# Vision transformer layer: patch embedding, attention, gated feed-forward, for 32 images

A Trainium2 kernel in raw Bass, and a series of changes to it. Each change is traced through the code, then its result is given.

The 32 images are taken in 11 groups of up to three, 114 token rows each, and the feed-forward part runs on chunks of up to two groups with six hidden tiles each. Every engine has its own hand-written stream, software-pipelined in slots: in slot `s` group `s + 2` is embedded, group `s + 1` has its queries and keys normalised, group `s` is scored, and groups `s - 1` and `s - 2` are attended and prepared for the feed-forward part. Slots 0 to 4 are unrolled, a `Fori` loop runs the following pairs of slots, and a written-out tail finishes the last groups. SBUF buffers and PSUM banks are reused from group to group, and counting semaphores with explicit `wait_ge` values are what orders the engines.

## The inputs

The reference program's inputs, by name, type and shape:

~~~text
x: float32 [32, 3, 96, 96]
cls_tok: float32 [1, 1, 256]
L0_tok_W: float32 [768, 256]
L0_tok_b: float32 [256]
L0_tok_cls_token: float32 [1, 1, 256]
L0_tok_pos_emb: float32 [37, 256]
L0_attn_qkv_w: float32 [768, 256]
L0_attn_qkv_b: float32 [768]
L0_attn_o_w: float32 [256, 256]
L0_attn_o_b: float32 [256]
L0_attn_q_norm_w: float32 [16]
L0_attn_q_norm_b: float32 [16]
L0_attn_k_norm_w: float32 [16]
L0_attn_k_norm_b: float32 [16]
L0_ffn_w_gate: int32 [768, 256]
L0_ffn_w_up: int32 [768, 256]
L0_ffn_w_down: int32 [256, 768]
~~~

## The kernel

This version passes the check below. Parts that the changes do not touch are left out, as marked.

~~~python
from contextlib import ExitStack
import concourse.bass as bass
from concourse import mybir
from concourse.alu_op_type import AluOpType as ALU
ACT = mybir.ActivationFunctionType
F32 = mybir.dt.float32
F16 = mybir.dt.float16
I32 = mybir.dt.int32
AX = mybir.AxisListType
P = 128
BANK = 512
IMAGES, CH, SIDE, PATCH = 32, 3, 96, 16
GRID = SIDE // PATCH
EMB = 256
KE = EMB // P
TOK = GRID * GRID + 2
TABLE = TOK + 2
FEAT = CH * PATCH * PATCH
KF = FEAT // P
HALF = PATCH // 2
GI = 3
GT = GI * TOK
NG = -(-IMAGES // GI)
LAST_ROWS = (IMAGES - GI * (NG - 1)) * TOK
XIMG = 16
XROWS = XIMG * GRID
XTILES = IMAGES // XIMG
HEADS, HD = 16, 16
QKV = 3 * EMB
SIDE_HEADS = P // TOK
CH_HEADS = P // HD
BLOCKS = GI * KE * SIDE_HEADS
SB = 2
PAIR = 2 * TOK
NPAIR = HEADS // 2
PT_IM = NPAIR * TOK
HID = 768
MT = HID // P
RING = 3
TAIL_RING = 4
CG = 2
NCH = -(-NG // CG)
LN_EPS = 1e-5
RSQRT_MAGIC = float(0x5F3759DF)
NEWTON_TURNS = 3
FFN_SLOT = 3
NEWTON_OPS = 3 * NEWTON_TURNS + 1
QUANT = 1.0 / 127.0
XSCALE = 2.0 ** 11
HSCALE = 2.0 ** -3
# ... lines 51 to 64 left out
def positive(n):
    return not isinstance(n, int) or n > 0
def vit_kernel(nc, x, cls_tok, w_emb, b_emb, cls_token, pos_emb, qkv_w, qkv_b, o_w, o_b,
               qn_w, qn_b, kn_w, kn_b, w_gate, w_up, w_down, out):
    with ExitStack() as ctx:
        def sb(name, shape, dt=F32):
            return ctx.enter_context(nc.sbuf_tensor(name, shape, dt))
        def sem(name):
            return ctx.enter_context(nc.semaphore(name))
# ... lines 74 to 139 left out
        def bank(name):
            return ctx.enter_context(nc.psum_tensor(name, [P, BANK], F32))
        score_ps = ctx.enter_context(nc.psum_tensor("score_ps", [P, SB, BANK], F32))
        spare_ps = ctx.enter_context(nc.psum_tensor("spare_ps", [P, 2, BANK], F32))
# ... lines 144 to 166 left out
        v2_free, o_done, x2t_done = sem("v2_free"), sem("o_done"), sem("x2t_done")
        h_ready, stats1_done, mv1_done, ve1_done = sem("h_ready"), sem("stats1_done"), sem("mv1_done"), sem("ve1_done")
        rstd1_done, xn1_done = sem("rstd1_done"), sem("xn1_done")
        res_ready, x1t_evac = sem("res_ready"), sem("x1t_evac")
        qk_ready, v_ready, sq_done, ss_done = sem("qk_ready"), sem("v_ready"), sem("sq_done"), sem("ss_done")
        newton_done = sem("newton_done")
        ve_qk_done, rstd_qk_done, qkn_done, qkt_evac = sem("ve_qk_done"), sem("rstd_qk_done"), sem("qkn_done"), sem("qkt_evac")
        max_done, sub_done, exp_done, sum_done = sem("max_done"), sem("sub_done"), sem("exp_done"), sem("sum_done")
        rsum_done, probs_ready, pt_evac, ot_evac = sem("rsum_done"), sem("probs_ready"), sem("pt_evac"), sem("ot_evac")
        h2_kept = sem("h2_kept")
        h2_ready, stats2_done, mv2_done, ve2_done = sem("h2_ready"), sem("stats2_done"), sem("mv2_done"), sem("ve2_done")
        rstd2_done, xn2_done, x2hi_done, x2lo_done = sem("rstd2_done"), sem("xn2_done"), sem("x2hi_done"), sem("x2lo_done")
        w16_ready, fwt_done, fwt_evac = sem("w16_ready"), sem("fwt_done"), sem("fwt_evac")
        gu_free, gu_done, tanh_done, gated_done = sem("gu_free"), sem("gu_done"), sem("tanh_done"), sem("gated_done")
        hhi_done, hlo_done, down_done = sem("hhi_done"), sem("hlo_done"), sem("down_done")
        acc_free, y_stored = sem("acc_free"), sem("y_stored")
        out_rows = out.rearrange("b t e -> (b t) e")
        FW_SETS = MT * KE
        FW_BATCH = 4
        QKT_EVACS = 2 * SIDE_HEADS
        PT_SPLIT = PT_IM + GT
        ACT_CUTS = 4
        XT_WP = 3
        XT_BATCHES = KF * (GRID // XT_WP)
        W_BATCHES = (QKV // P) * KE // 4 + KE * KE // 4
        AHEAD = 2
        LOOP_SLOT = FFN_SLOT + 2
        steady = (NG - AHEAD - LOOP_SLOT) // 2
        assert LOOP_SLOT + 2 * steady == NG - AHEAD and NCH * CG == NG + 1
        g0, g1, g2 = (Group(0, n) for n in range(3))
        g7, g8, g9, g10 = (Group(0, NG - n) for n in (4, 3, 2, 1))
        c2, c3, c4, c5 = (Chunk(0, FFN_SLOT + 2 * (NCH - n)) for n in (4, 3, 2, 1))
        def tail_tile(c, m):
            return c.n * MT + m - (c3.n * MT + MT // 2) if isinstance(c.n, int) else -1
        def in_tail(c, m):
            return tail_tile(c, m) >= 0
        def ring(c, m):
            return tail_tile(c, m) % TAIL_RING if in_tail(c, m) else m % RING
        def gu_bank(c, m):
            return (emb_ps, gu_ps, score_ps[:, 1], ptq_ps0)[tail_tile(c, m) % TAIL_RING] if in_tail(c, m) else gu_ps
        def x2_bank(g):
            return ptq_ps1 if isinstance(g.n, int) and g.n >= g9.n else out_ps
        def acc_bank(c):
            return score_ps[:, 0] if in_tail(c, 0) and c.n == c5.n else acc_ps
        def x_bank(n):
            return x_banks[n % len(x_banks)]
        def x_bank_free(eng, n):
# ... lines 214 to 216 left out
            elif used >= 0:
                eng.wait_ge(xt_evac_dve if used % 2 else xt_evac_act, used // 2 + 1)
        FIRST_XS = LOOP_SLOT + AHEAD
        def embedded_from_xpt(g):
            return isinstance(g.n, int) and g.n < FIRST_XS
        def xs_turns(g):
            return g.turn - (FIRST_XS + (g.buf - FIRST_XS) % 2) // 2 + 1
        def ffn_batches(w):
            return range(w * FW_SETS // FW_BATCH, (w + 1) * FW_SETS // FW_BATCH)
        def slots(eng, run_slot):
            for s in range(LOOP_SLOT):
                run_slot(0, s)
            with eng.Fori(0, steady) as i:
                run_slot(i, LOOP_SLOT)
                run_slot(i, LOOP_SLOT + 1)
# ... lines 232 to 238 left out
        PIECES = 5
        def kh_slots(j):
            second = SIDE_HEADS + (j + 1) % SIDE_HEADS
            return slice(j, second + 1, second - j)
        def half_patches(t, f):
            return xrow[0:XROWS, t, f // 2, (f % 2) * HALF:(f % 2 + 1) * HALF]
        def xcut_at(f):
            return xcut[0:XROWS, f // 2, f % 2].rearrange("p w (a b) -> p a w b", b=PATCH)
        def emb_bank(g):
            return out_ps if isinstance(g.n, int) and g.n in (1, 2) else emb_ps
        def x_turned(n):
            return x_bank(n)[:, 0:XT_WP * XROWS].rearrange("p (wp b hp) -> p wp b hp", wp=XT_WP, b=XIMG)
# ... lines 251 to 256 left out
        def _(sp):
            x_dram = x.rearrange("b c (hp p1) w -> b hp c (p1 w)", p1=PATCH)
            xrow_flat = xrow.rearrange("p t c a w b -> p t c (a w b)")
            def load_x(t):
                for c in range(CH):
                    sp.dma_start(xrow_flat[0:XROWS, t, c], x_dram[t * XIMG:(t + 1) * XIMG, :, c]).then_inc(x_loaded[t][c], 16)
# ... lines 263 to 290 left out
            def slot(i, s):
                move_v(Group(i, s + 1))
# ... lines 293 to 295 left out
            for c in range(NCH):
                sp.wait_ge(acc_free, c + 2)
                for g in range(c * CG, min((c + 1) * CG, NG)):
                    rows = GT if g < NG - 1 else LAST_ROWS
                    sp.dma_start(out_rows[g * GT:g * GT + rows], h2[0:rows, g]).then_inc(y_stored, 16)
            sp.wait_ge(y_stored, 16 * NG)
        @block.gpsimd
        def _(pool):
            nc.gpsimd.memset(ident[:], 0.0).then_inc(ident_zero, 1)
            pool.wait_ge(ident_zero, 1)
            nc.gpsimd.affine_select(out=ident[:], in_=ident[:], compare_op=ALU.not_equal, fill=1.0, base=0,
                                    pattern=[[-1, P]], channel_multiplier=1).then_inc(ident_ready, 1)
            nc.gpsimd.memset(row_sel[:], 0.0).then_inc(sel_zero, 1)
            images = [[0, GI], [1, TOK]]
            pool.wait_ge(sel_zero, 1)
            nc.gpsimd.affine_select(out=row_sel[:], in_=row_sel[:], compare_op=ALU.not_equal, fill=1.0, base=0,
                                    pattern=images, channel_multiplier=-1).then_inc(sel_zero, 1)
            pool.wait_ge(sel_zero, 2)
            nc.gpsimd.affine_select(out=row_sel[:], in_=row_sel[:], compare_op=ALU.not_equal, fill=1.0, base=-1 - P * TOK,
                                    pattern=images, channel_multiplier=P).then_inc(sel_zero, 1)
            pool.wait_ge(sel_zero, 3)
            nc.gpsimd.affine_select(out=row_sel[:], in_=row_sel[:], compare_op=ALU.is_gt, fill=1.0, base=2 + P * (TOK + 1),
                                    pattern=[[0, GI], [-1, TOK]], channel_multiplier=-P).then_inc(sel_ready, 1)
            nc.gpsimd.memset(xpt[:, :, IMAGES:(NG + 1) * GI, :], 0.0)
            nc.gpsimd.memset(xpt[:, :, 0:IMAGES, 0:2], 0.0).then_inc(xpt_zeroed, 1)
            nc.gpsimd.memset(mhalf[:], -0.5).then_inc(mhalf_ready, 1)
            for b in range(2):
                nc.gpsimd.memset(v2[:, b], 0.0).then_inc(v2_free, 1)
            pool.wait_ge(wo_loaded, 16)
            for t in range(KE):
                for dst, src in pair_order(wo_pairs[:, t], wo_raw[:, t]):
                    nc.gpsimd.tensor_copy(dst, src).then_inc(wo_ordered, 1)
            pool.wait_ge(rows_loaded, 16 * 2)
            pool.wait_ge(mhalf_ready, 1)
            def residual(g):
                if not g.real:
                    return
                pool.wait_ge(h_ready, g.n + 1)
                nc.gpsimd.tensor_tensor(h2[0:GT, g.n], h_emb[0:GT, g.buf], bo[0:GT], ALU.add).then_inc(res_ready, 1)
            def rstd_of_tokens(g):
                if not g.real:
                    return
                pool.wait_ge(ve1_done, g.n + 1)
                nc.gpsimd.tensor_tensor(rstd1[0:GT, g.buf:g.buf + 1], ve1[0:GT, g.buf:g.buf + 1],
                                        mhalf[0:GT], ALU.pow).then_inc(rstd1_done, 1)
            def rstd_of_residual(g):
                if not g.real:
                    return
                pool.wait_ge(ve2_done, g.n + 1)
                nc.gpsimd.tensor_tensor(rstd2[0:GT], ve2[0:GT], mhalf[0:GT], ALU.pow).then_inc(rstd2_done, 1)
            def keep_residual(g):
                if not g.real:
                    return
                pool.wait_ge(h2_ready, g.n + 1)
                nc.gpsimd.tensor_copy(h2[0:GT, g.n], hcur[0:GT]).then_inc(h2_kept, 1)
            def norm_qk(g):
                if not g.real:
                    return
                pool.wait_ge(rstd_qk_done, g.n + 1)
                view = qk[0:GT, g.buf].rearrange("p (h d) -> p h d", d=HD)
                nc.gpsimd.tensor_tensor(view, view, rstd_qk[0:GT, g.buf].unsqueeze(2).to_broadcast([GT, 2 * HEADS, HD]),
                                        ALU.mult).then_inc(qkn_done, 1)
            def norm_probs(g):
                if not g.real:
                    return
                pool.wait_ge(rsum_done, g.n + 1)
                view = prob[0:GT, g.buf]
                nc.gpsimd.tensor_tensor(view, view, rsum[0:GT, g.buf].unsqueeze(2).to_broadcast([GT, BLOCKS, TOK]),
                                        ALU.mult).then_inc(probs_ready, 1)
            def low_hidden(c, m):
                if not c.real:
                    return
                n, T = c.n * MT + m, CG * GT
                pool.wait_ge(hhi_done, n + 1)
                nc.gpsimd.tensor_tensor(hlo[:, ring(c, m), 0:T], hf[:, ring(c, m), 0:T], hhi[:, ring(c, m), 0:T], ALU.subtract).then_inc(hlo_done, 1)
            def slot(i, s):
                c, first = Chunk(i, s), s % 2 == 1
                rstd_of_tokens(Group(i, s + 2))
                residual(Group(i, s + 2))
                if not first:
                    low_hidden(c, 3)
                norm_qk(Group(i, s + 1))
                if first:
                    low_hidden(c, 0)
                    norm_probs(Group(i, s))
                    low_hidden(c, 1)
                    rstd_of_residual(Group(i, s - 1))
                    keep_residual(Group(i, s - 1))
                    low_hidden(c, 2)
                else:
                    low_hidden(c, 4)
                    norm_probs(Group(i, s))
                    low_hidden(c, 5)
                    rstd_of_residual(Group(i, s - 1))
                    keep_residual(Group(i, s - 1))
            for g in (g0, g1):
                rstd_of_tokens(g)
                residual(g)
            for f in range(ACT_CUTS, KF):
                pool.wait_ge(x_loaded[1][f // 2], 16)
                pool.wait_ge(xt_done, 2 * (f + 1))
                nc.gpsimd.tensor_copy(xcut_at(f), half_patches(1, f)).then_inc(xcut_pool_ready, 1)
            norm_qk(g0)
            slots(pool, slot)
            norm_qk(g10)
            low_hidden(c3, 0)
            norm_probs(g9)
            low_hidden(c3, 1)
            rstd_of_residual(g8)
            keep_residual(g8)
            low_hidden(c3, 2)
            low_hidden(c3, 3)
            norm_probs(g10)
            low_hidden(c3, 4)
            rstd_of_residual(g9)
            low_hidden(c3, 5)
            keep_residual(g9)
            rstd_of_residual(g10)
            low_hidden(c4, 0)
            low_hidden(c4, 1)
            keep_residual(g10)
            for m in range(2, MT):
                low_hidden(c4, m)
            for m in range(c5.tiles):
                low_hidden(c5, m)
        @block.tensor
        def _(pe):
            pe.wait_ge(ident_ready, 1)
            def turn_x(t):
                for f in range(KF):
                    if t == 0 or f < ACT_CUTS:
                        pe.wait_ge(xcut_ready[t], f + 1)
                    else:
                        pe.wait_ge(xcut_pool_ready, f + 1 - ACT_CUTS)
                    for w0 in range(0, GRID, XT_WP):
# ... lines 431 to 452 left out
            def embed(g):
# ... lines 454 to 465 left out
                for f in range(KF):
                    features = xpt[:, f, g.n * GI:(g.n + 1) * GI].rearrange("p b t -> p (b t)") if embedded_from_xpt(g) else xs[:, g.buf, f]
                    mm = pe.matmul(emb_bank(g)[0:GT, 0:EMB], features, wemb[:, f // 2, f % 2], start=(f == 0), stop=(f == KF - 1))
                mm.then_inc(emb_done, 1)
            def turn_xn1(g):
                if not g.real:
                    return
                pe.wait_ge(xn1_done, g.n + 1)
                if emb_bank(g) is not emb_ps and positive(g.n - 1):
                    pe.wait_ge(qkt_evac, QKT_EVACS * (g.n - 1))
                for k in range(KE):
                    mm = pe.transpose(emb_ps[:, k * GT:(k + 1) * GT], xn1[0:GT, g.buf, k * P:(k + 1) * P], ident[0:GT, 0:GT])
                mm.then_inc(x1t_done, 1)
            def project_qk(g):
                if not g.real:
                    return
                pe.wait_ge(x1t_evac, g.n + 1)
                if positive(g.n - 2):
                    pe.wait_ge(pt_evac, 2 * (g.n - 2))
                elif g.n == 2:
                    pe.wait_ge(wt_evac, W_BATCHES)
                for k in range(KE):
                    mm = pe.matmul(ptq_ps0[0:GT], x1t[:, g.buf, k], wqkv[:, k, 0:2 * EMB], start=(k == 0), stop=(k == KE - 1))
                mm.then_inc(qk_done, 1)
            def project_v(g):
                if not g.real:
                    return
                for k in range(KE):
                    mm = pe.matmul(ptq_ps1[0:GT, 0:EMB], x1t[:, g.buf, k], wqkv[:, k, 2 * EMB:QKV], start=(k == 0), stop=(k == KE - 1))
                mm.then_inc(v_done, 1)
            def turn_qk(g):
                if not g.real:
                    return
                pe.wait_ge(qkn_done, g.n + 1)
                if g.real and (not isinstance(g.n, int) or g.n + 1 < NG):
                    pe.wait_ge(x1t_evac, g.n + 2)
                for k in range(2 * KE):
                    mm = pe.transpose(emb_ps[:, k * GT:(k + 1) * GT], qk[0:GT, g.buf, k * P:(k + 1) * P], ident[0:GT, 0:GT])
                mm.then_inc(qkt_done, 1)
            def scores(g):
                if not g.real:
                    return
                pe.wait_ge(qkt_evac, QKT_EVACS * (g.n + 1))
                if positive(g.n):
                    pe.wait_ge(sub_done, g.n)
                for a in range(KE):
                    for im in range(GI):
                        bank, at = divmod((im * KE + a) * SIDE_HEADS, BLOCKS // SB)
                        mm = pe.matmul(score_ps[0:GT, bank, at * TOK:(at + SIDE_HEADS) * TOK],
                                       qh[:, a, im].rearrange("p i q -> p (i q)"),
                                       kh[:, a * SIDE_HEADS:(a + 1) * SIDE_HEADS, im * TOK:(im + 1) * TOK], start=True, stop=True)
                mm.then_inc(scores_done, 1)
            def turn_probs(g):
# ... lines 519 to 521 left out
                if not isinstance(g.n, int) or g.n + 2 < NG:
                    pe.wait_ge(qk_ready, g.n + 3)
                    pe.wait_ge(v_ready, g.n + 3)
                for w in range(BLOCKS // 2):
# ... lines 526 to 534 left out
            def attend(g):
                if not g.real:
                    return
                pe.wait_ge(pt_evac, 2 * (g.n + 1))
                pe.wait_ge(v_moved[g.buf], 16 * 2 * GI * (g.turn + 1))
                if positive(g.n):
                    if not isinstance(g.n, int) or g.n < NG - 1:
                        pe.wait_ge(x2lo_done, g.n)
                    else:
                        pe.wait_ge(h2_ready, g.n)
                for a in range(KE):
                    for im in range(GI):
                        for c in range(NPAIR // KE):
                            at = im * PT_IM + (a * (NPAIR // KE) + c) * TOK
                            mm = pe.matmul(out_ps[c * 32:(c + 1) * 32, a * GT + im * TOK:a * GT + (im + 1) * TOK],
                                           v2[:, g.buf, im, :, a * (NPAIR // KE) + c],
                                           pt[:, at:at + TOK], start=True, stop=True)
                mm.then_inc(v2_free, 1)
            def project_out(g):
# ... lines 554 to 558 left out
                mm.then_inc(o_done, 1)
            def turn_xn2(g):
                if not g.real:
                    return
                pe.wait_ge(xn2_done, g.n + 1)
                if x2_bank(g) is not out_ps:
                    pe.wait_ge(pt_evac, 2 * NG)
                    pe.wait_ge(x2lo_done, g9.n)
                for k in range(KE):
                    mm = pe.transpose(x2_bank(g)[:, k * GT:(k + 1) * GT], xn2[0:GT, k * P:(k + 1) * P], ident[0:GT, 0:GT])
                mm.then_inc(x2t_done, 1)
            def gate_up(c, m):
                if not c.real:
                    return
                T = CG * GT
                if m == 0:
                    pe.wait_ge(x2lo_done, c.n * CG + c.groups)
                n, bank = c.n * MT + m, gu_bank(c, m)
                if not in_tail(c, m):
                    pe.wait_ge(gu_free, n + 1)
                elif tail_tile(c, m) < TAIL_RING:
                    first_use = [(qkt_evac, QKT_EVACS * NG),
                                 (gu_free, n),
                                 (sub_done, NG),
                                 (pt_evac, 2 * NG)]
                    pe.wait_ge(*first_use[tail_tile(c, m)])
                else:
                    pe.wait_ge(gu_free, n + 2 - TAIL_RING)
                for u, w in enumerate((wgt, wut)):
                    for q in range(c.folds):
                        cols, t = T // c.folds, m * c.folds + q
                        for k in range(KE):
                            for part in (x2hi, x2lo):
                                mm = pe.matmul(bank[:, u * T + q * cols:u * T + (q + 1) * cols], w[:, k, t * P:(t + 1) * P],
                                               part[:, k, bass.ds(c.n * T, cols)],
                                               start=(k == 0 and part is x2hi), stop=(k == KE - 1 and part is x2lo))
                mm.then_inc(gu_done, 1)
            def down(c, m):
                if not c.real:
                    return
                pe.wait_ge(hhi_done, c.n * MT + m + 1)
                pe.wait_ge(hlo_done, c.n * MT + m + 1)
                if m == 0 and acc_bank(c) is acc_ps:
                    pe.wait_ge(acc_free, c.n + 1)
                for q in range(CG):
                    group, t = (q, m) if c.folds == 1 else (0, m * c.folds + q)
                    for part in (hhi, hlo):
                        mm = pe.matmul(acc_bank(c)[0:GT, group * EMB:(group + 1) * EMB], part[:, ring(c, m), q * GT:(q + 1) * GT], wdt[:, t],
                                       start=(m == 0 and q == 0 and part is hhi), stop=(t == MT - 1 and part is hlo), skip_group_check=True)
                mm.then_inc(down_done, 1)
            def slot(i, s):
                c, first = Chunk(i, s), s % 2 == 1
                if s > 0:
                    embed(Group(i, s + 2))
                if first:
                    down(Chunk(i, s - 2), 5)
                if not first:
                    down(c, 1)
                    gate_up(c, 3)
                    down(c, 2)
                turn_xn2(Group(i, s - 2))
                turn_probs(Group(i, s - 1))
                scores(Group(i, s))
                if 0 <= s < 3:
                    turn_ffn_weights(ffn_batches(s))
                if first:
                    gate_up(c, 0)
                else:
                    down(c, 3)
                    gate_up(c, 4)
                turn_xn1(Group(i, s + 2))
                attend(Group(i, s - 1))
                turn_qk(Group(i, s + 1))
                project_qk(Group(i, s + 2))
                gate_up(c, 1 if first else 5)
                project_v(Group(i, s + 2))
                down(c, 0 if first else 4)
                project_out(Group(i, s - 1))
                if first:
                    gate_up(c, 2)
            def turn_ffn_weights(batches):
                pe.wait_ge(ident16_ready, 1)
                pe.wait_ge(w16_ready, 3)
                for b in batches:
                    if b == 0:
                        pe.wait_ge(xt_evac_act, (XTILES - 1) * XT_BATCHES + XT_BATCHES // 2)
                    if b >= 2:
                        pe.wait_ge(fwt_evac, b - 1)
                    for q in range(FW_BATCH):
                        w, n = divmod(b * FW_BATCH + q, FW_SETS)
                        src = w16[:, w, n * P:(n + 1) * P]
                        mm = pe.transpose(spare_ps[:, b % 2].bitcast(F16)[:, q * P:(q + 1) * P], src, ident16[:])
                    mm.then_inc(fwt_done, 1)
            embed(g0)
            pe.wait_ge(tok_added, 1)
            embed(g1)
            turn_xn1(g0)
            pe.wait_ge(wt_evac, 4)
            pe.wait_ge(qkv_w_centred, KE)
            project_qk(g0)
            project_v(g0)
            turn_xn1(g1)
            embed(g2)
            pe.wait_ge(qk_ready, 1)
            pe.wait_ge(v_ready, 1)
            project_qk(g1)
            project_v(g1)
            turn_x(1)
            pe.wait_ge(wo_ordered, KE * PIECES)
            pe.wait_ge(qk_ready, 2)
            pe.wait_ge(v_ready, 2)
            turn_weights(wo_pairs, KE, KE, 4)
            turn_qk(g0)
            slots(pe, slot)
            scores(g9)
            turn_xn2(g7)
            down(c2, 5)
            turn_probs(g8)
            gate_up(c3, 0)
            attend(g8)
            turn_qk(g10)
            gate_up(c3, 1)
            project_out(g8)
            down(c3, 0)
            gate_up(c3, 2)
            scores(g10)
            down(c3, 1)
            gate_up(c3, 3)
            turn_probs(g9)
            turn_xn2(g8)
            down(c3, 2)
            gate_up(c3, 4)
            attend(g9)
            down(c3, 3)
            project_out(g9)
            gate_up(c3, 5)
            turn_probs(g10)
            down(c3, 4)
            turn_xn2(g9)
            attend(g10)
            down(c3, 5)
            project_out(g10)
            gate_up(c4, 0)
            gate_up(c4, 1)
            gate_up(c4, 2)
            gate_up(c4, 3)
            turn_xn2(g10)
            down(c4, 0)
            gate_up(c4, 4)
# ... lines 708 to 716 left out
        def _(act):
# ... lines 718 to 780 left out
            def evac_qt(g, copies):
                if not g.real:
                    return
                for c in copies:
                    act.wait_ge(qkt_done, g.n + 1)
                    nc.scalar.activation(qh[:, :, :, c], emb_ps[:, 0:KE * GT].rearrange("p (a i t) -> p a i t", a=KE, i=GI),
                                         ACT.Identity, bias=qln[:, 2, c:c + 1], scale=qln[:, 1, c:c + 1]).then_inc(qkt_evac, 1)
            def squares(g):
                if not g.real:
                    return
                act.wait_ge(qk_ready, g.n + 1)
                if positive(g.n):
                    act.wait_ge(ss_done, g.n)
                nc.scalar.activation(sq[0:GT], qk[0:GT, g.buf], ACT.Square).then_inc(sq_done, 1)
            def high_x2(g):
                if not g.real:
# ... lines 797 to 799 left out
            def tanh_gate(c, m):
                if not c.real:
                    return
                T = CG * GT
                act.wait_ge(gu_done, c.n * MT + m + 1)
                nc.scalar.activation(th[:, ring(c, m), 0:T], gu_bank(c, m)[:, 0:T], ACT.Tanh, scale=0.5 * QUANT / XSCALE).then_inc(tanh_done, 1)
            def high_hidden(c, m):
                if not c.real:
                    return
                T = CG * GT
# ... lines 810 to 907 left out
        def _(dve):
# ... lines 909 to 927 left out
            for k in range(KE):
                dve.wait_ge(means_done, KE + k)
                nc.vector.tensor_scalar(wmean[:, k], wmean[:, k], 1.0 / HD, None, ALU.mult).then_inc(means_done, 1)
                dve.wait_ge(means_done, KE + k + 1)
                view = wqkv[:, k, 0:2 * EMB].rearrange("p (h d) -> p h d", d=HD)
                nc.vector.tensor_tensor(view, view, wmean[:, k].unsqueeze(2).to_broadcast([P, 2 * HEADS, HD]), ALU.subtract).then_inc(qkv_w_centred, 1)
            dve.wait_ge(tok_added, 1)
            def centre_bias():
                dve.wait_ge(rows_loaded, 16 * 2)
                bview = bqkv[0:GT, 0:2 * EMB].rearrange("p (h d) -> p h d", d=HD)
                nc.vector.tensor_reduce(bmean[0:GT], bview, AX.X, ALU.add).then_inc(bmeans_done, 1)
                dve.wait_ge(bmeans_done, 1)
                nc.vector.tensor_scalar(bmean[0:GT], bmean[0:GT], 1.0 / HD, None, ALU.mult).then_inc(bmeans_done, 1)
                dve.wait_ge(bmeans_done, 2)
                nc.vector.tensor_tensor(bview, bview, bmean[0:GT].unsqueeze(2).to_broadcast([GT, 2 * HEADS, HD]), ALU.subtract).then_inc(qkv_w_centred, 1)
                dve.wait_ge(qkv_w_centred, KE + 1)
            def pair_v_bias():
                for to, of in pair_order(bv[0:GT], bqkv[0:GT, 2 * EMB:QKV]):
                    nc.vector.tensor_copy(to, of).then_inc(bv_ready, 1)
                dve.wait_ge(bv_ready, PIECES)
            def place_ln_params():
                dve.wait_ge(cols_loaded, 16 * 4)
                dve.wait_ge(par_ready, 4)
                for side, ln in enumerate((qln, kln)):
                    for n in range(2):
                        nc.vector.tensor_scalar(ln[:, 1 + n], ln[:, 0], lnp[:, 2 * side + n:2 * side + n + 1], None, ALU.mult).then_inc(qln_ready, 1)
            def shift_scores(g):
                if not g.real:
                    return
                view = score_ps[0:GT, :, 0:BLOCKS // SB * TOK].rearrange("p j (b k) -> p j b k", k=TOK)
                largest = smax[0:GT, g.buf].rearrange("p (j b) -> p j b", j=SB)
                dve.wait_ge(scores_done, g.n + 1)
                nc.vector.tensor_reduce(largest, view, AX.X, ALU.max).then_inc(max_done, 1)
                dve.wait_ge(max_done, g.n + 1)
                if positive(g.n - 1):
                    dve.wait_ge(pt_done, 2 * (g.n - 1))
                nc.vector.tensor_tensor(prob[0:GT, g.buf].rearrange("p (j b) k -> p j b k", j=SB), view,
                                        largest.unsqueeze(3).to_broadcast([GT, SB, BLOCKS // SB, TOK]),
                                        ALU.subtract).then_inc(sub_done, 1)
            def embed_tokens(g):
                if not g.real:
                    return
                dve.wait_ge(emb_done, g.n + 1)
                if positive(g.n - 1):
                    dve.wait_ge(res_ready, g.n - 1)
                nc.vector.tensor_tensor(h_emb[0:GT, g.buf], emb_bank(g)[0:GT, 0:EMB], tok_add[0:GT], ALU.add).then_inc(h_ready, 1)
                dve.wait_ge(h_ready, g.n + 1)
                nc.vector.bn_stats(stats1[0:GT, g.buf], h_emb[0:GT, g.buf]).then_inc(stats1_done, 1)
# ... lines 976 to 988 left out
            def norm_tokens(g):
                if not g.real:
                    return
                dve.wait_ge(rstd1_done, g.n + 1)
                if positive(g.n - 1):
                    dve.wait_ge(x1t_done, g.n - 1)
                nc.vector.tensor_scalar(xn1[0:GT, g.buf], h_emb[0:GT, g.buf], mv1[0:GT, g.buf, 0:1], rstd1[0:GT, g.buf:g.buf + 1],
                                        ALU.subtract, ALU.mult).then_inc(xn1_done, 1)
            def add_attention(g):
                if not g.real:
# ... lines 999 to 1006 left out
            def residual_variance(g):
# ... lines 1008 to 1010 left out
                dve.wait_ge(mv2_done, g.n + 1)
                nc.vector.tensor_scalar(ve2[0:GT], mv2[0:GT, 1:2], LN_EPS, XSCALE ** -2, ALU.add, ALU.mult).then_inc(ve2_done, 1)
            def norm_residual(g):
                if not g.real:
                    return
                dve.wait_ge(rstd2_done, g.n + 1)
                nc.vector.tensor_scalar(xn2[0:GT], hcur[0:GT], mv2[0:GT, 0:1], rstd2[0:GT], ALU.subtract, ALU.mult).then_inc(xn2_done, 1)
            def bias_qk(g):
                if not g.real:
                    return
                dve.wait_ge(qk_done, g.n + 1)
                if positive(g.n - 1):
                    dve.wait_ge(qkt_done, g.n - 1)
                nc.vector.tensor_tensor(qk[0:GT, g.buf], ptq_ps0[0:GT], bqkv[0:GT, 0:2 * EMB], ALU.add).then_inc(qk_ready, 1)
            def bias_v(g):
                if not g.real:
                    return
                dve.wait_ge(v_done, g.n + 1)
                if positive(g.turn):
                    dve.wait_ge(v_moved[g.buf], 16 * 2 * GI * g.turn)
                nc.vector.tensor_tensor(vt[0:GT, g.buf].rearrange("p q d c -> p q c d"), ptq_ps1[0:GT, 0:EMB].rearrange("p (c q d) -> p q c d", q=2, d=HD),
                                        bv[0:GT].rearrange("p (c q d) -> p q c d", q=2, d=HD), ALU.add).then_inc(v_ready, 1)
            def sum_squares(g):
                if not g.real:
                    return
                dve.wait_ge(sq_done, g.n + 1)
                nc.vector.tensor_reduce(ss[0:GT, g.buf], sq[0:GT].rearrange("p (h d) -> p h d", d=HD), AX.X, ALU.add).then_inc(ss_done, 1)
            def variance_qk(g):
                if not g.real:
                    return
                dve.wait_ge(ss_done, g.n + 1)
                nc.vector.tensor_scalar(ve_qk[0:GT], ss[0:GT, g.buf], 1.0 / HD, LN_EPS, ALU.mult, ALU.add).then_inc(ve_qk_done, 1)
            def guess_rstd(g):
                if not g.real:
                    return
                y, half = rstd_qk[0:GT, g.buf], newton[0:GT]
                dve.wait_ge(ve_qk_done, g.n + 1)
                if positive(g.n - 1):
                    dve.wait_ge(qkn_done, g.n - 1)
                nc.vector.tensor_scalar(half.bitcast(I32), ve_qk[0:GT].bitcast(I32), 1, None, ALU.arith_shift_right).then_inc(newton_done, 1)
                dve.wait_ge(newton_done, g.n * NEWTON_OPS + 1)
                nc.vector.tensor_scalar(y.bitcast(I32), half.bitcast(I32), -1.0, RSQRT_MAGIC, ALU.mult, ALU.add).then_inc(newton_done, 1)
            def newton_turn(g, t):
                if not g.real:
                    return
                y, half = rstd_qk[0:GT, g.buf], newton[0:GT]
                count = g.n * NEWTON_OPS + 3 * t + 2
                dve.wait_ge(newton_done, count)
                nc.vector.scalar_tensor_tensor(out=half, in0=y, scalar=-0.5, in1=y, op0=ALU.mult, op1=ALU.mult).then_inc(newton_done, 1)
                dve.wait_ge(newton_done, count + 1)
                nc.vector.tensor_tensor(half, half, ve_qk[0:GT], ALU.mult).then_inc(newton_done, 1)
                dve.wait_ge(newton_done, count + 2)
                nc.vector.scalar_tensor_tensor(out=y, in0=half, scalar=1.5, in1=y, op0=ALU.add, op1=ALU.mult)\
                    .then_inc(newton_done if t < NEWTON_TURNS - 1 else rstd_qk_done, 1)
            def low_x2(g):
                if not g.real:
                    return
                dve.wait_ge(x2hi_done, g.n + 1)
                nc.vector.tensor_tensor(x2lo[:, :, bass.ds(g.n * GT, GT)], x2_bank(g)[:, 0:KE * GT].rearrange("p (k t) -> p k t", k=KE),
                                        x2hi[:, :, bass.ds(g.n * GT, GT)], ALU.subtract).then_inc(x2lo_done, 1)
            def hidden(c, m):
                if not c.real:
                    return
                n, T = c.n * MT + m, CG * GT
                dve.wait_ge(tanh_done, n + 1)
                nc.vector.scalar_tensor_tensor(out=th[:, ring(c, m), 0:T], in0=th[:, ring(c, m), 0:T], scalar=1.0, in1=gu_bank(c, m)[:, 0:T],
                                               op0=ALU.add, op1=ALU.mult).then_inc(gated_done, 1)
                dve.wait_ge(gated_done, n + 1)
                nc.vector.scalar_tensor_tensor(out=hf[:, ring(c, m), 0:T], in0=gu_bank(c, m)[:, T:2 * T], scalar=0.5 * (QUANT / XSCALE) ** 2 * HSCALE,
                                               in1=th[:, ring(c, m), 0:T], op0=ALU.mult, op1=ALU.mult).then_inc(gu_free, 1)
            def add_ffn(c):
                if not c.real:
                    return
                dve.wait_ge(down_done, c.n * MT + c.tiles)
                dve.wait_ge(h2_kept, c.n * CG + c.groups)
                for q in range(c.groups):
                    row = h2[0:GT, c.n * CG + q]
                    y = nc.vector.scalar_tensor_tensor(out=row, in0=acc_bank(c)[0:GT, q * EMB:(q + 1) * EMB], scalar=QUANT / HSCALE,
                                                       in1=row, op0=ALU.mult, op1=ALU.add)
                y.then_inc(acc_free, 1)
            def slot(i, s):
                embedded, attended = Group(i, s + 2), Group(i, s - 1)
                c, first = Chunk(i, s), s % 2 == 1
                embed_tokens(embedded)
                if first:
                    low_x2(Group(i, s - 2))
                if embedded.real:
                    dve.wait_ge(stats1_done, embedded.n + 1)
                newton_turn(Group(i, s + 1), 0)
                token_variance(embedded)
                newton_turn(Group(i, s + 1), 1)
                norm_tokens(embedded)
                if not first:
                    hidden(c, 3)
                    low_x2(Group(i, s - 2))
                newton_turn(Group(i, s + 1), 2)
                shift_scores(Group(i, s))
                if first:
                    add_ffn(Chunk(i, s - 2))
                hidden(c, 0 if first else 4)
                sum_probs(Group(i, s))
                bias_qk(embedded)
                hidden(c, 1 if first else 5)
                bias_v(embedded)
                add_attention(attended)
                if attended.real:
                    dve.wait_ge(stats2_done, attended.n + 1)
                sum_squares(embedded)
                residual_variance(attended)
                if first:
                    hidden(c, 2)
                variance_qk(embedded)
                guess_rstd(embedded)
                norm_residual(attended)
            for g in (g0, g1):
                embed_tokens(g)
                dve.wait_ge(stats1_done, g.n + 1)
                token_variance(g)
                norm_tokens(g)
            centre_bias()
            bias_qk(g0)
            pair_v_bias()
            bias_v(g0)
            sum_squares(g0)
            variance_qk(g0)
            guess_rstd(g0)
            for t in range(NEWTON_TURNS):
                newton_turn(g0, t)
            bias_qk(g1)
            bias_v(g1)
            sum_squares(g1)
            variance_qk(g1)
            guess_rstd(g1)
            place_ln_params()
            for w in range(3):
                dve.wait_ge(ffn_loaded[w], 16)
                nc.vector.tensor_copy(w16[:, w], wraw[:, w]).then_inc(w16_ready, 1)
            slots(dve, slot)
            newton_turn(g10, 0)
            low_x2(g7)
            newton_turn(g10, 1)
            newton_turn(g10, 2)
            hidden(c3, 0)
            shift_scores(g9)
            add_ffn(c2)
            hidden(c3, 1)
            sum_probs(g9)
            add_attention(g8)
            dve.wait_ge(stats2_done, g8.n + 1)
            hidden(c3, 2)
            residual_variance(g8)
            norm_residual(g8)
            shift_scores(g10)
            hidden(c3, 3)
            low_x2(g8)
            sum_probs(g10)
            hidden(c3, 4)
# ... lines 1168 to 1171 left out
            norm_residual(g9)
            low_x2(g9)
            add_ffn(c3)
            add_attention(g10)
# ... lines 1176 to 1180 left out
            hidden(c4, 2)
            low_x2(g10)
            hidden(c4, 3)
            hidden(c4, 4)
# ... lines 1185 to 1190 left out
_INS = ["x", "cls_tok", "L0_tok_W", "L0_tok_b", "L0_tok_cls_token", "L0_tok_pos_emb", "L0_attn_qkv_w", "L0_attn_qkv_b",
        "L0_attn_o_w", "L0_attn_o_b", "L0_attn_q_norm_w", "L0_attn_q_norm_b", "L0_attn_k_norm_w", "L0_attn_k_norm_b",
        "L0_ffn_w_gate", "L0_ffn_w_up", "L0_ffn_w_down"]
def kernel(**inputs):
# ... lines 1195 to 1199 left out
    for name in _INS:
        a = _np.ascontiguousarray(inputs[name])
        arrays[f"in_{name}"] = a
        args.append(nc.dram_tensor(f"in_{name}", a.shape, mybir.dt.from_np(a.dtype), kind="ExternalInput").ap())
    args.append(nc.dram_tensor("out_0", (IMAGES, TOK, EMB), F32, kind="ExternalOutput").ap())
# ... lines 1205 to 1208 left out
~~~

## The check

Each version is built for the chip and then run in the instruction-level simulator with its race detector on. The run must end, and the outputs must be finite and agree with the reference within bounds. A version can fail by a data race (a PSUM bank conflict among them), a semaphore race, a deadlock, NaN or inf, wrong values, a read of memory that it has not written, or a refusal by the build. The simulator fills memory that was never written with NaN and refuses most reads of bytes that still belong to an earlier tile.

## Change 1, to the kernel above

~~~diff
--- before.py
+++ after.py
@@ -355,6 +355,10 @@
                 view = qk[0:GT, g.buf].rearrange("p (h d) -> p h d", d=HD)
                 nc.gpsimd.tensor_tensor(view, view, rstd_qk[0:GT, g.buf].unsqueeze(2).to_broadcast([GT, 2 * HEADS, HD]),
                                         ALU.mult).then_inc(qkn_done, 1)
+            def squares(g):
+                pool.wait_ge(qk_ready, g.n + 1)
+                pool.wait_ge(ss_done, g.n)
+                nc.gpsimd.tensor_tensor(sq[0:GT], qk[0:GT, g.buf], qk[0:GT, g.buf], ALU.mult).then_inc(sq_done, 1)
             def norm_probs(g):
                 if not g.real:
                     return
@@ -370,8 +374,9 @@
                 nc.gpsimd.tensor_tensor(hlo[:, ring(c, m), 0:T], hf[:, ring(c, m), 0:T], hhi[:, ring(c, m), 0:T], ALU.subtract).then_inc(hlo_done, 1)
             def slot(i, s):
                 c, first = Chunk(i, s), s % 2 == 1
-                rstd_of_tokens(Group(i, s + 2))
-                residual(Group(i, s + 2))
+                if s > 0:
+                    rstd_of_tokens(Group(i, s + 2))
+                    residual(Group(i, s + 2))
                 if not first:
                     low_hidden(c, 3)
                 norm_qk(Group(i, s + 1))
@@ -396,6 +401,9 @@
                 pool.wait_ge(xt_done, 2 * (f + 1))
                 nc.gpsimd.tensor_copy(xcut_at(f), half_patches(1, f)).then_inc(xcut_pool_ready, 1)
             norm_qk(g0)
+            squares(g1)
+            rstd_of_tokens(g2)
+            residual(g2)
             slots(pool, slot)
             norm_qk(g10)
             low_hidden(c3, 0)
~~~

The change adds a `squares` function to the Pool stream, called for `g1` before the slots, and takes `rstd_of_tokens(g2)` and `residual(g2)` out of slot 0 to just after it. Two things are to be checked: whether `sq` has exactly one writer and `sq_done` one increment per group, and whether the waits on `ve1_done` and `h_ready` for `g2` can be met at their new position.

On the scalar engine, `squares` writes `sq[0:GT]` and raises `sq_done`; for `g1` it waits for `qk_ready` at 2 and `ss_done` at 1. No other printed function of the kernel raises `sq_done`, and `sum_squares(g1)` waits for 2, so that engine already squares `g1`. The diff edits only the Pool stream. The new Pool `squares(g1)` writes the same `sq[0:GT]` behind the same two values.

`sum_squares(g0)` and `bias_qk(g1)` therefore release both writers, and neither waits for the other. The Trainium skill's architecture page states that engines run in parallel and synchronize only through semaphores, so the two writes of `sq` are unordered. The count breaks too: `sq_done` reaches 3 within `g1`, the value `sum_squares(g2)` awaits. That wait can then pass before `g2` is squared.

`rstd_of_tokens(g2)` and `residual(g2)` opened Pool slot 0, directly after `norm_qk(g0)`. They keep that place, with only `squares(g1)` in between, whose waits the vector prologue meets. That move is harmless; the double write of `sq` is a data race.

Verdict: it fails with a data race.

Result: the version failed with a data race.

~~~text
RaceCondition: Single-core race (core 0)
WRITE(sq) without proper synchronization with prior op WRITE(sq) which is Pool instruction #34, but this WRITE is only synchronized with Pool instructions through #29.
Prior Instruction I-235 :  PL TensorTensor wait:S[ss_done]>=1 out=[dt.float32@sq_set:[[512, 114], [1, 512]]] in=[dt.float32@qk_set+512:[[1024, 114], [1, 512]], dt.float32@qk_set+512:[[1024, 114], [1, 512]]] op=AluOpType.mult  update:S[sq_done]++1
Current Instruction I-1892 : ACT Activation wait:S[ss_done]>=1 out=[dt.float32@sq_set:[[512, 114], [1, 512]]] in=[dt.float32@qk_set+512:[[1024, 114], [1, 512]], 0, 1, 0] func=ActivationFunctionType.Square  update:S[sq_done]++1
~~~

## Change 2, to the kernel above

~~~diff
--- before.py
+++ after.py
@@ -1092,8 +1092,6 @@
                 embedded, attended = Group(i, s + 2), Group(i, s - 1)
                 c, first = Chunk(i, s), s % 2 == 1
                 embed_tokens(embedded)
-                if first:
-                    low_x2(Group(i, s - 2))
                 if embedded.real:
                     dve.wait_ge(stats1_done, embedded.n + 1)
                 newton_turn(Group(i, s + 1), 0)
@@ -1102,7 +1100,7 @@
                 norm_tokens(embedded)
                 if not first:
                     hidden(c, 3)
-                    low_x2(Group(i, s - 2))
+                low_x2(Group(i, s - 2))
                 newton_turn(Group(i, s + 1), 2)
                 shift_scores(Group(i, s))
                 if first:
@@ -1129,7 +1127,6 @@
                 norm_tokens(g)
             centre_bias()
             bias_qk(g0)
-            pair_v_bias()
             bias_v(g0)
             sum_squares(g0)
             variance_qk(g0)
@@ -1141,7 +1138,6 @@
             sum_squares(g1)
             variance_qk(g1)
             guess_rstd(g1)
-            place_ln_params()
             for w in range(3):
                 dve.wait_ge(ffn_loaded[w], 16)
                 nc.vector.tensor_copy(w16[:, w], wraw[:, w]).then_inc(w16_ready, 1)
~~~

The change moves `low_x2` behind `norm_tokens` in odd vector slots, as in even ones, and drops the calls of `pair_v_bias` and `place_ln_params`. Two things are to be checked: whether everything that waits on `x2lo_done` can still advance with `low_x2` issued later, and whether `bv`, `qln` and `kln` are written, and their semaphores raised, before `bias_v` and the `qh`/`kh` evacuations use them.

In an odd slot `s` from 3 on, `low_x2(Group(i, s - 2))` raises `x2lo_done` to `s - 1`. `attend` of group `s - 1` and `gate_up(c, 0)` wait for that value, 2 in slot 3. The last call now in front, `norm_tokens`, needs `rstd1_done` at `s + 3` and `x1t_done` at `s + 1`. Pool opens its slot with `rstd_of_tokens`; the tensor engine opens its slot with `embed` and issued `turn_xn1` for group `s` two slots earlier. None stands behind a wait on `x2lo_done` at `s - 1`, so it still advances.

`bv` has one printed writer, the `tensor_copy` in `pair_v_bias`, and its only call is gone. `bias_v(g0)` waits for `v_done` at 1 and then adds `bv[0:GT]`, bytes that nothing wrote. Whatever those bytes hold would enter `vt`.

Columns 1 and 2 of `qln` and `kln` lose their writer as well. `evac_qt(g0)` reads `qln` only after `qkt_done`, hence after `qkn_done` and `rstd_qk_done`, which `newton_turn(g0, 2)` raises. The Trainium skill's PSUM page calls the VectorE queue strict FIFO, and `bias_v(g0)` precedes that turn, so `bv` is read first.

Verdict: it reads memory that it has not written, or goes out of bounds.

Result: the version read memory that it had not written, or went out of bounds.

~~~text
RuntimeError: Attempt to read data for sbuf tensor bv (id: 28) accessed memory that's uninitialized
~~~

## Change 3, to the kernel above

~~~diff
--- before.py
+++ after.py
@@ -621,15 +621,13 @@
                 scores(Group(i, s))
                 if 0 <= s < 3:
                     turn_ffn_weights(ffn_batches(s))
-                if first:
-                    gate_up(c, 0)
-                else:
+                gate_up(c, 0 if first else 4)
+                turn_xn1(Group(i, s + 2))
+                if not first:
                     down(c, 3)
-                    gate_up(c, 4)
-                turn_xn1(Group(i, s + 2))
                 attend(Group(i, s - 1))
+                project_qk(Group(i, s + 2))
                 turn_qk(Group(i, s + 1))
-                project_qk(Group(i, s + 2))
                 gate_up(c, 1 if first else 5)
                 project_v(Group(i, s + 2))
                 down(c, 0 if first else 4)
~~~

The change reorders the tensor engine's slot: in even slots `gate_up(c, 4)` and `turn_xn1` now precede `down(c, 3)`, and in every slot `project_qk` precedes `turn_qk`. Two things are to be checked: whether `gate_up(c, 4)` can get `gu_free` and leave the ring slot of `down(c, 3)` intact, and whether `ptq_ps0` is free and `x1t_evac` reachable when `project_qk` runs before `turn_qk`.

`gate_up(c, 4)` waits for `gu_free` at `6 * c.n + 5`. `hidden` raises `gu_free` once per tile, and the first tile already waits for 1, so this value comes from `hidden(c, 3)`, which needs `gate_up(c, 3)`, issued earlier in the slot, and nothing of `down(c, 3)`. With `m % RING`, tiles 3, 4 and 5 use ring slots 0, 1 and 2. Slots 1 and 2 were last read by `down(c, 1)` and `down(c, 2)`, both issued before; slot 0 next belongs to tile 0 of the following chunk, in the next slot. The data of `down(c, 3)` stays intact. `turn_xn1` waits for `xn1_done`, which `norm_tokens` raises ahead of `hidden(c, 3)` in the vector slot, so it needs nothing of `down(c, 3)` either.

`project_qk` of group `s + 2` waits for `x1t_evac` at `s + 3`. `turn_qk` of group `s + 1` waits for `g.n + 2`, the same value, so it was always reachable without `turn_qk`. `pt_evac` at `2 * s` was already awaited by `attend`; in slot 0, `wt_evac` at 4 and `qk_ready` at 2 were awaited by the prologue. `turn_qk` writes `emb_ps`, `project_qk` writes `ptq_ps0`. The following `bias_qk` waits for `qkt_done` at `s + 1`, covering `turn_qk` of group `s`, the previous user of its `qk` buffer.

Verdict: it passes the check.

Result: the version passed the check.

## Change 4, on top of change 3

~~~diff
--- before.py
+++ after.py
@@ -616,9 +616,12 @@
                     down(c, 1)
                     gate_up(c, 3)
                     down(c, 2)
-                turn_xn2(Group(i, s - 2))
+                if s > FFN_SLOT:
+                    turn_xn2(Group(i, s - 2))
                 turn_probs(Group(i, s - 1))
                 scores(Group(i, s))
+                if s <= FFN_SLOT:
+                    turn_xn2(Group(i, s - 2))
                 if 0 <= s < 3:
                     turn_ffn_weights(ffn_batches(s))
                 gate_up(c, 0 if first else 4)
@@ -626,8 +629,11 @@
                 if not first:
                     down(c, 3)
                 attend(Group(i, s - 1))
+                if s <= FFN_SLOT:
+                    turn_qk(Group(i, s + 1))
                 project_qk(Group(i, s + 2))
-                turn_qk(Group(i, s + 1))
+                if s > FFN_SLOT:
+                    turn_qk(Group(i, s + 1))
                 gate_up(c, 1 if first else 5)
                 project_v(Group(i, s + 2))
                 down(c, 0 if first else 4)
~~~

The change makes the order depend on the slot: up to `FFN_SLOT`, `turn_xn2` follows `scores` and `turn_qk` precedes `project_qk`; later slots keep the previous order. Two things are to be checked: whether `turn_probs` and `scores` need nothing that other engines issue behind a wait on `x2t_done`, and whether `emb_ps` and `ptq_ps0` are free for `turn_qk` and `project_qk` in either order.

The move of `turn_xn2` has an effect only where its group is real, in slots 2 and 3. There it waits for `xn2_done` at `s - 1`, raised by `norm_residual`, the last vector call of slot `s - 1`. In front of that call stand `shift_scores`, `sum_probs`, `bias_qk` and `bias_v`, which give `sub_done` at `s` and `qk_ready` and `v_ready` at `s + 2`. Pool's `norm_probs` of group `s - 1` likewise precedes the `rstd_of_residual` that `norm_residual` awaits. `scores` also needs `qkt_evac` at `6 * (s + 1)`; `embed` of group `s + 2` overwrites that `emb_ps` content earlier in the slot, so the race-free version it starts from has it before `turn_xn2`. Nothing that the printed waits of `turn_probs` and `scores` need sits behind `x2t_done` of group `s - 2`, and `attend` and `gate_up(c, 0)` still follow `turn_xn2`.

`turn_qk` writes `emb_ps` and `project_qk` writes `ptq_ps0`; both wait for `x1t_evac` at `s + 3`, and `attend` has already waited for `pt_evac` at `2 * s`. The `qkn_done` for `turn_qk` comes from Pool's `norm_qk`, which awaits the last `newton_turn` of group `s + 1`; the vector engine issues that turn before `bias_qk` of group `s + 2`. Neither call needs the other, so both orders hold.

Verdict: it passes the check.

Result: the version passed the check.
